# A change to a kernel

A Trainium2 kernel in Tile for eight cores. Each change is traced through the code before it is run; then its result is given, and at the end why.

## The inputs

From the reference program:

~~~python
kernel_name = 'mk_conv_preact_d2_conv_nchw256_8f5d54'
~~~

The reference program's inputs, by name, type and shape, before any split over the cores:

~~~text
x: bfloat16 [8, 256, 56, 56]
L0_conv_w1: bfloat16 [128, 256]
L0_conv_b1: bfloat16 [128]
L0_conv_w2: bfloat16 [3136, 128]
L0_conv_b2: bfloat16 [3136]
L1_conv_weight: bfloat16 [256, 256, 3, 3]
L1_conv_bias: bfloat16 [256]
L1_conv_ln_weight: bfloat16 [256]
L1_conv_ln_bias: bfloat16 [256]
~~~

## The kernel

This version passes the check below. Lines that stand in the diff are not repeated here, as marked.

~~~python
import numpy as np
from concourse import mybir
import concourse.bass as bass
from concourse.libnrt import PhysicalAddress, get_dma_mask_from_physical, logical_to_physical_core_id
BF = mybir.dt.bfloat16
F16 = mybir.dt.float16
F32 = mybir.dt.float32
ALU = mybir.AluOpType
ACT = mybir.ActivationFunctionType
# ... lines 10 to 19 stand in the diff
def _consts():
    p = np.arange(128)
    ind1 = ((p[:, None] // 4) == ((p[None, :] % 64) // 2)).astype(np.float32) / 25088.0
    indx = ((p[:, None] // 4) == (p[None, :] // 4)).astype(np.float32) / 25088.0
    ind2 = (((p[:, None] % 64) // 2) == ((p[None, :] % 64) // 2)).astype(np.float32) / 25088.0
    ident = np.eye(128, dtype=np.float32)
    ones = np.ones((128, 128), np.float32)
    return np.concatenate([ind1, indx, ind2, ident, ones], axis=1)
def _constb():
    import ml_dtypes
    p = np.arange(128)
# ... lines 31 to 85 stand in the diff
    nc = tc.nc
    out = outs[0]
    x = ins["x"][0].rearrange("c h w -> c (h w)")
    mult, add, sub, mx_, mn_ = ALU.mult, ALU.add, ALU.subtract, ALU.max, ALU.min
    ET = mybir.EngineType
    import contextlib
    stack = contextlib.ExitStack()
    with stack:
        keep = stack.enter_context(tc.sbuf_pool(name="keep", bufs=1))
        small = keep
        cst = keep.tile([128, 640], F32, name="cst")
        cstb = keep.tile([128, 192], BF, name="cstb")
        table = nc.inline_tensor(_consts())
        tableb = nc.inline_tensor(_constb())
        XS = keep.tile([128, 2, 3136], BF, name="XS", tag="xs_x1")
        gx = keep.tile([128, 1], F32, name="gx")
        gall = keep.tile([128, 8], F32, name="gall")
        ind1, indx, ind2 = cst[:, 0:128], cst[:, 128:256], cst[:, 256:384]
        identf, ones = cst[:, 384:512], cst[:, 512:640]
        ident, sel = cstb[:, 0:128], cstb[:, 128:192]
        l0 = contextlib.ExitStack()
        lp = l0.enter_context(tc.sbuf_pool(name="lp", bufs=1))
        psl = l0.enter_context(tc.psum_pool(name="psl", bufs=1))
        def wtile(dt=F32):
# ... lines 110 to 116 stand in the diff
        b1f = lp.tile([128, 1], F32, name="b1f")
        xr = keep.tile([128, 6144], BF, name="xrt", tag="xr_w")[:, 0:4 * (R0 * 56 + 2)].rearrange("p (s q) -> p s q", s=4)
        H = lp.tile([128, 4, 62, 62], BF, name="H")
        V = lp.tile([128, 4, 62, 62], BF, name="V")
# ... lines 121 to 136 stand in the diff
        lnw_b = small.tile([128, 3, 2], BF, name="lnw_b")
        lnw = small.tile([128, 3, 2], F32, name="lnw")
        xs_src = x.rearrange("(p t) q -> p (t q)", t=2)
        XSf = XS[:].rearrange("p t q -> p (t q)")
        w2g = ins["L0_conv_w2"].rearrange("(g p) r -> g p r", p=49)
        b2g = ins["L0_conv_b2"].rearrange("(g p) -> g p", p=49)
        xg = x.rearrange("(g s) q -> g s q", s=4)
        wv = ins["L1_conv_weight"].rearrange("o (g h s) a b -> h s g o (a b)", h=2, s=2)
        L = R0 * 56
        with tc.manual_schedule(engines={ET.SP, ET.Activation, ET.PE, ET.DVE, ET.Pool}):
            nc.scalar.preload_act_table_set("sqrt_and_others")
            for i in range(7):
                eng = nc.scalar if i in (1, 3) else nc.sync
                eng.dma_start(out=XSf[:, i * 896:(i + 1) * 896], in_=xs_src[:, i * 896:(i + 1) * 896])
                if i == 3:
                    nc.scalar.dma_start(out=cst[:, 0:256], in_=table[:, 0:256])
                    nc.scalar.dma_start(out=cstb[:, 0:192], in_=tableb[:, 0:192])
                    nc.scalar.dma_start(out=w1n[:], in_=ins["L0_conv_w1"][:, :])
            nc.sync.dma_start(out=w2n[:, 14:35], in_=w2g[:, 14:35])
            nc.sync.dma_start(out=xr[0:64, :, 1:1 + L], in_=xg[:, :, 0:L])
            nc.sync.dma_start(out=xr[64:128, :, 0:L], in_=xg[:, :, 0:L])
            nc.sync.dma_start(out=b1t[:], in_=ins["L0_conv_b1"].rearrange("(r o) -> r o", o=1))
            nc.sync.dma_start(out=b2t[0:64], in_=b2g)
            nc.sync.dma_start(out=b2t[64:128, 0:48], in_=b2g[:, 1:49])
            nc.sync.dma_start(out=w2n[:, 0:14], in_=w2g[:, 0:14])
            nc.sync.dma_start(out=w2n[:, 35:49], in_=w2g[:, 35:49])
            nc.sync.dma_start(out=cst[:, 256:640], in_=table[:, 256:640])
            nc.vector.memset(H[:, :, 0:3, :], 0.0)
            nc.vector.memset(H[:, :, 3:3 + R0, 0:3], 0.0)
            nc.vector.memset(H[:, :, 3:3 + R0, 58:62], 0.0)
            nc.vector.memset(H[:, :, 59:62, :], 0.0)
            nc.gpsimd.memset(XN[:, :, :, 0:3], 0.0)
            nc.gpsimd.memset(XN[:, :, :, 59:62], 0.0)
            nc.gpsimd.memset(w2T[:, 24, 64:128], 0.0)
            nc.gpsimd.memset(V[:, :, 0:2, :], 0.0)
            nc.gpsimd.memset(V[0:64, :, 2:3, :], 0.0)
            nc.gpsimd.memset(V[:, :, 59:62, :], 0.0)
            nc.gpsimd.memset(V[64:128, :, 58:59, :], 0.0)
            bst = lp.tile([128, 9, 6], F32, name="bst")
            ast = small.tile([128, 2, 3], F32, name="ast")
            for k, (a, n) in enumerate([(896, 896), (2688, 896), (4928, 448)]):
                seg = XSf[:, a:a + n]
                nc.scalar.activation(junk[:, 0:n], seg, ACT.Identity, accum_out=ast[:, 0, k:k + 1])
                nc.scalar.activation(junk[:, 0:n], seg, ACT.Square, accum_out=ast[:, 1, k:k + 1])
            dsegs = [0, 448, 1792, 2240, 3584, 4032, 4480, 5376, 5824]
            for k, a in enumerate(dsegs):
                nc.vector.bn_stats(bst[:, k, :], XSf[:, a:a + 448])
            mv = small.tile([128, 2], F32, name="mv")
            nc.vector.bn_aggr(mv[:], bst[:].rearrange("p a b -> p (a b)"))
            m2 = small.tile([128, 1], F32, name="m2")
            nc.vector.scalar_tensor_tensor(mv[:, 1:2], mv[:, 0:1], mv[:, 0:1], mv[:, 1:2], mult, add)
            asum = small.tile([128, 2], F32, name="asum")
            st = small.tile([128, 2], F32, name="st")
            nc.vector.tensor_reduce(asum[:], ast[:], AX.X, add)
            nc.vector.scalar_tensor_tensor(st[:], mv[:], 4032.0, asum[:], mult, add)
            tps = wtile(BF)
            for t in range(2):
                nc.tensor.transpose(tps[:, 0, t * 128:(t + 1) * 128], w1n[:, t::2], ident)
            nc.scalar.copy(w1T[:].rearrange("p s r -> p (s r)"), tps[:, 0, 0:256])
            def w2trans(ks):
                tp = wtile(BF)
                tpf = tp[:].rearrange("p a b -> p (a b)")
                for n, k in enumerate(ks):
                    kind, ki, kj = PAIRS[ORDER[k]]
                    for j in range(2):
                        if kind == "V" and ki == 6 and j:
                            continue
                        tap = 7 * ki + kj + j if kind == "H" else 7 * (ki + j) + 6
                        nc.tensor.transpose(tpf[:, n * 128 + j * 64:n * 128 + j * 64 + 64], w2n[:, tap, :], ident[0:64, 0:64])
                N = len(ks) * 128 - (64 if ks[-1] == 24 else 0)
                return tpf[:, 0:N], w2T[:].rearrange("p a b -> p (a b)")[:, ks[0] * 128:ks[0] * 128 + N]
            def tr(ks):
                ta, da = w2trans(ks)
                nc.scalar.copy(da, ta)
            tr(list(range(0, 4)))
            gps = wtile()
            nc.tensor.matmul(gps[:, 0, 0:2], ind1, st[:], start=True, stop=True)
            nc.tensor.matmul(gps[:, 0, 2:4], indx, st[:], start=True, stop=True)
            tr(list(range(4, 9)))
            g1 = small.tile([128, 2, 2], F32, name="g1")
            nc.vector.tensor_copy(g1[:].rearrange("p a b -> p (a b)"), gps[:, 0, 0:4])
            mean1 = g1[:, 0, 0:1]
            var1 = small.tile([128, 2], F32, name="var1")
            nc.vector.tensor_mul(var1[:], g1[:, :, 0], g1[:, :, 0])
            nc.vector.tensor_sub(var1[:], g1[:, :, 1], var1[:])
            nc.vector.tensor_scalar(var1[:], var1[:], 0.0, 1e-5, mx_, add)
            std1 = small.tile([128, 2], F32, name="std1")
            nc.scalar.activation(std1[:], var1[:], ACT.Sqrt)
            rstd1 = small.tile([128, 2], F32, name="rstd1")
            nc.vector.reciprocal(rstd1[:], std1[:])
            nmr1 = small.tile([128, 2], F32, name="nmr1")
            nc.vector.scalar_tensor_tensor(nmr1[:], g1[:, :, 0], -1.0, rstd1[:], mult, mult)
            rp, np_ = rstd1[:, 0:1], nmr1[:, 0:1]
            rx, nx = rstd1[:, 1:2], nmr1[:, 1:2]
            def xn_rows(eng, a, b):
                o = XN[:, :, a:b, 3:59]
                i = XS[:, :, a * 56:b * 56].rearrange("p t (r w) -> p t r w", w=56)
                if eng == "v":
# ... lines 235 to 251 stand in the diff
            nc.scalar.activation(H[:, 3, 3:3 + R0, 3:58], src[:, 3, :, 0:55], ACT.Identity, bias=np_, scale=rp)
            src2 = xr[:, :, 0:L].rearrange("p s (r w) -> p s r w", w=56)
            nc.gpsimd.tensor_scalar(H[0:64, :, 3:3 + R0, 58], src[0:64, :, :, 55], rp[0:64], np_[0:64], mult, add)
            nc.gpsimd.tensor_scalar(H[64:128, :, 3:3 + R0, 2], src2[64:128, :, :, 0], rp[64:128], np_[64:128], mult, add)
            nc.gpsimd.tensor_copy(b1f[:], b1t[:])
            nc.gpsimd.tensor_copy(b2f[:, 0:21].rearrange("p (a b) -> p a b", b=3), b2t[:].rearrange("p (a b) -> p a b", b=7)[:, :, 0:6:2])
            nc.gpsimd.tensor_copy(b2f[0:64, 21:25], b2t[0:64, 6:49:14])
            nc.gpsimd.tensor_copy(b2f[64:128, 21:24], b2t[64:128, 12:41:14])
# ... lines 260 to 272 stand in the diff
            pr_pool = l0.enter_context(tc.sbuf_pool(name="pr", bufs=4))
# ... lines 274 to 291 stand in the diff
                c, k = e[3], e[4]
                kind, ki, kj, r0, r1, c0, c1 = geom(c, k)
                h1 = h1s[c]
# ... lines 295 to 312 stand in the diff
                kind, ki, kj, r0, r1, c0, c1 = geom(c, k)
                if k == 0:
# ... lines 315 to 358 stand in the diff
                    xf_ = XN[sh::2].rearrange("p t r w -> p t (r w)")[:, :, a * 62:b * 62]
                    def dst(T, lo, off):
                        return T[lo:lo + 64, s_].rearrange("p t r w -> p t (r w)")[:, :, (a + 3) * 62 - off:(b + 3) * 62 - off]
                    if "H" in part:
                        nc.sync.dma_start(out=dst(H, 0, 0), in_=xf_)
                        nc.sync.dma_start(out=dst(H, 64, 1), in_=xf_)
                    if "V" in part:
                        nc.sync.dma_start(out=dst(V, 0, 0), in_=xf_)
                        nc.sync.dma_start(out=dst(V, 64, 62), in_=xf_)
            def prep_w():
                for s in range(2):
                    for h in range(2):
                        nc.sync.dma_start(out=wloc[h * 64:(h + 1) * 64, s], in_=wv[h, s])
                for j, nm in enumerate(("L1_conv_ln_weight", "L1_conv_ln_bias", "L1_conv_bias")):
                    v = ins[nm].rearrange("(g h s) -> h g s", h=2, s=2)
                    for h in range(2):
                        nc.sync.dma_start(out=lnw_b[h * 64:(h + 1) * 64, j, :], in_=v[h])
            dl = small.tile([128, 2], F32, name="dl")
            def gather(dst, src, pattern):
                with tc.collective(replica_groups=[list(range(8))], shared_outs=[dst], sems=1) as cc:
                    inc = cc.remote_dma_broadcast_einops(dst, src, remote_sem=cc.sems[0], repeat=pattern)
                    cc.wait_inc(cc.sems[0], inc, acquire=[dst])
            def wsum():
                nc.scalar.activation(junk[:, 0:576], wloc[:].rearrange("p s o t -> p (s o t)"), ACT.Abs, accum_out=wabs[:, 0:1])
            def wtot():
                dps = wtile()
                nc.tensor.matmul(dps[:, 0, 0:1], ones, wabs[:, 0:1], start=True, stop=True)
                nc.scalar.copy(ga[:], dps[:, 0, 0:1])
            def wdelta():
                nc.vector.tensor_reduce(dl[:, 1:2], gaall[:], AX.X, add)
                nc.vector.tensor_scalar(dl[:, 0:1], dl[:, 1:2], -0.7 / 589824.0, None, mult)
                nc.vector.tensor_scalar(dl[:, 1:2], dl[:, 1:2], 0.7 / 589824.0, None, mult)
                nc.vector.tensor_copy(lnw[:], lnw_b[:])
            def wtern():
                nc.vector.tensor_scalar(wgt[:], wloc[:], dl[:, 1:2], None, ALU.is_gt)
                nc.vector.tensor_scalar(wlt[:], wloc[:], dl[:, 0:1], None, ALU.is_lt)
                nc.vector.tensor_sub(wgt[:], wgt[:], wlt[:])
            def wcomb():
                q = wgt[:].rearrange("p s o (a b) -> p s b a o", b=3)
                a = [q[:, :, :, j, :] for j in range(3)]
                nc.vector.tensor_add(w02[:], a[0], a[2])
                nc.vector.tensor_add(wP[:, :, :, 1, :], w02[:], a[1])
                nc.vector.tensor_sub(wP[:, :, :, 2, :], w02[:], a[1])
# ... lines 402 to 408 stand in the diff
            n = [0]
            def at(t, f, *a):
                n[0] += 1
                evs.append((t, n[0], f, a))
# ... lines 413 to 511 stand in the diff
            gather(gall[:], gx[:], "R p f -> S p (R f)")
            gam = small.tile([128, 1], F32, name="gam")
            qi = small.tile([128, 1], F32, name="qi")
            A = small.tile([128, 2], F32, name="A")
# ... lines 516 to 536 stand in the diff
        nc.gpsimd.memset(xq[:, :, 1:57, 57:58], 1536.0)
        psc = stack.enter_context(tc.psum_pool(name="psc", bufs=4, reuse_waits="tile"))
        ep = stack.enter_context(tc.sbuf_pool(name="ep", bufs=3, reuse_waits="tile"))
        edges = [0] + [min(56, 2 * PB[k + 1] + 1) for k in range(NCH)]
        def quant(k):
            a, b = edges[k], edges[k + 1]
# ... lines 543 to 554 stand in the diff
            o = [T[j][:, :, pa:pb, :] for j in range(4)]
            for s in range(2):
                nc.vector.scalar_tensor_tensor(o[1][:, s], d[1][:, s], -3072.0, d[2][:, s], add, add)
            nc.vector.tensor_tensor(o[2], d[2], d[1], sub)
            nc.vector.tensor_tensor(o[0], d[0], d[2], sub)
            nc.vector.tensor_tensor(o[3], d[3], d[1], sub)
        def fin(k):
            a, b = 2 * PB[k] * 56, 2 * PB[k + 1] * 56
            for s in range(2):
                nc.scalar.activation(xf[:, s, a:b], x1[:, s, a:b], ACT.Identity, bias=bo[:, s:s + 1])
        def conv(k):
            pa, pb = PB[k], PB[k + 1]
            n = (pb - pa) * 56
            for so in range(2):
                bank = [psc.tile([128, 512], F32, name=f"y{u}") for u in range(2)]
                ev = [ep.tile([128, 2, 224], F16, name=f"ev{u}") for u in range(2)]
                uv = ep.tile([128, 4, 2, 56], F16, name="uv")
                for u, js in enumerate(((1, 2), (0, 3))):
                    for r, j in enumerate(js):
                        m = 0
                        for si in range(2):
                            for dx in range(3):
                                nc.tensor.matmul(bank[u][:, r * 224:r * 224 + n], wW[:, so, si, dx, j, :], T[j][:, si, pa:pb, dx:dx + 56],
                                                 start=(m == 0), stop=(m == 5), skip_group_check=True)
                                m += 1
                    nc.scalar.activation(ev[u][:, :, 0:n], bank[u][:, 0:448].rearrange("p (r c) -> p r c", r=2)[:, :, 0:n], ACT.Identity, scale=0.01 / 256.0)
                    if u == 0:
                        e4 = [ev[0][:, q, 0:n].rearrange("p (r w) -> p r w", w=56) for q in range(2)]
                        nc.vector.tensor_tensor(uv[:, 0:pb - pa, 0, :], e4[0], e4[1], add)
                        nc.vector.tensor_tensor(uv[:, 0:pb - pa, 1, :], e4[0], e4[1], sub)
                nc.vector.tensor_tensor(uv[:, 0:pb - pa], uv[:, 0:pb - pa], ev[1][:, :, 0:n].rearrange("p e (r w) -> p r e w", w=56), add)
                nc.vector.scalar_tensor_tensor(ch[k][:, so, :], uv[:, 0:pb - pa].rearrange("p r e w -> p (r e w)"), gam[:], xf[:, so, 2 * pa * 56:2 * pb * 56], mult, add)
        with tc.manual_schedule(engines={ET.Activation, ET.PE, ET.DVE}):
            quant(0)
            trans(0)
            quant(1)
            trans(1)
            fin(0)
            for k in range(NCH):
                if k + 2 < NCH:
                    quant(k + 2)
                    trans(k + 2)
                if k + 1 < NCH:
# ... lines 598 to 604 stand in the diff
                if rank != 0:
# ... lines 606 to 612 stand in the diff
                    for r in range(1, 8):
                        src = PhysicalAddress.from_phys(logical_to_physical_core_id(base + r, arm.node_id_4), node_id=arm.node_id_4)
# ... lines 615 to 623 stand in the diff
~~~

## The check

Each version is built for the chip and then run in the instruction-level simulator with its race detector on. The run must end, and the outputs must be finite and agree with the reference within bounds. A version can fail by a data race, a semaphore race, a deadlock, NaN or inf, wrong values, a read of memory that it has not written, or a refusal by the build. The simulator fills memory that was never written with NaN and refuses most reads of bytes that still belong to an earlier tile. Tile gives a tile its slot at its first write; tiles of one tag take their slots in the order in which the code first writes them, while other ready work may be reordered; a deadlock over slots is found when the kernel is built.

## Change 1, to the kernel above

~~~diff
--- before.py
+++ after.py
@@ -10,10 +10,10 @@
 AX = mybir.AxisListType
 PAIRS = [("H", ki, kj) for ki in range(7) for kj in (0, 2, 4)] + [("V", ki, 6) for ki in (0, 2, 4, 6)]
 NPAIR = len(PAIRS)
-NROW = 14
+Y0 = [0, 16, 32, 48, 56]
 NCHUNK = 4
-CHROWS = 8
-NCH = 7
+MAXR = 16
+HR = 8
 def input_shard_spec():
     ax = ("core_a", "core_b", "hbm")
     return {"x": (ax, None, None, None), "L1_conv_weight": (ax, None, None, None)}
@@ -31,55 +31,68 @@
     ident = np.eye(128, dtype=np.float32)
     sel = ((p[:, None] % 64) == np.arange(64)[None, :]).astype(np.float32)
     return np.concatenate([ident, sel], axis=1).astype(ml_dtypes.bfloat16)
-def _rows(kind, ki, y0):
+def _rows(kind, ki, c):
     kis = [ki] if kind == "H" or ki == 6 else [ki, ki + 1]
     lo = min(max(0, 3 - k) for k in kis)
     hi = max(min(56, 59 - k) for k in kis)
-    return max(lo, y0) - y0, min(hi, y0 + NROW) - y0
+    return max(lo, Y0[c]) - Y0[c], min(hi, Y0[c + 1]) - Y0[c]
 def _cols(kind, kj):
     if kind == "H":
         return (2, 56) if kj == 0 else (0, 56)
     return (0, 54)
 ORDER = [10, 6, 7, 8, 9, 11, 12, 13, 14] + [0, 1, 2, 3, 4, 5] + [15, 16, 17, 18, 19, 20] + [21, 22, 23, 24]
-R0 = 17
+R0 = 19
+T_XN = [1000, 2700, 4400]
+T_DELTA, T_TERN, T_COMB = 56000, 58000, 60000
+T_MM = [None, 77500, 114000]
+EXTRAS = sorted([(T_XN[0], 600), (T_XN[1], 600), (T_XN[2], 600), (T_DELTA, 350), (T_TERN, 800), (T_COMB, 1300),
+                 (T_MM[1], 2000), (T_MM[2], 3100)])
 def _plan():
     dve, pool = 0.0, 0.0
     todo = [[k for k in range(NPAIR)] for _ in range(NCHUNK)]
     ev = []
+    ex = list(EXTRAS)
     def cost(c, k):
         kind, ki, kj = PAIRS[ORDER[k]]
-        r0, r1 = _rows(kind, ki, c * NROW)
+        r0, r1 = _rows(kind, ki, c)
         c0, c1 = _cols(kind, kj) if k else (0, 56)
         return 4 * (r1 - r0) * (c1 - c0)
-    extra = {c: 0.0 for c in range(NCHUNK)}
     c = 0
     while c < NCHUNK:
         if not todo[c]:
             c += 1
             continue
+        while ex and dve >= ex[0][0]:
+            dve += ex.pop(0)[1]
         left = sum(cost(c, k) for k in todo[c])
         if pool <= dve:
             cc, kk = c, None
             if todo[c][0] != 0:
                 kk = todo[c][0]
                 end = dve + (left - cost(c, kk)) / 1.92
-                if pool + cost(c, kk) * 1.965 > end + 900:
+                if pool + cost(c, kk) * 1.965 > end + 300:
                     kk = None
             if kk is None and c + 1 < NCHUNK and todo[c][0] != 0:
                 cc = c + 1
                 kk = todo[cc][1] if todo[cc][0] == 0 else todo[cc][0]
             if kk is not None:
                 d = cost(cc, kk) * 1.965 + 30
-                ev.append((pool, pool + d, "P", cc, kk))
+                ev.append((pool, pool + d, "P", cc, kk, 0, 4))
                 pool += d
                 todo[cc].remove(kk)
                 continue
-            pool = max(pool, dve) + 1.0
-            if todo[c][0] != 0 and c + 1 >= NCHUNK:
-                pool = 1e9
+            if c + 1 == NCHUNK:
+                k = todo[c].pop(0)
+                d = 75 + 0.75 * cost(c, k) / 1.92
+                ev.append((dve, dve + d, "D", c, k, 0, 3))
+                st = max(pool, dve)
+                pool = st + 30 + 0.25 * cost(c, k) * 1.965
+                ev.append((st + 1, pool, "P", c, k, 3, 4))
+                dve += d
+                continue
         k = todo[c].pop(0)
         d = 75 + cost(c, k) / 1.92
-        ev.append((dve, dve + d, "D", c, k))
+        ev.append((dve, dve + d, "D", c, k, 0, 4))
         dve += d
     return ev
 def kernel(tc, ins, outs):
@@ -110,7 +123,7 @@
             n = 512 if dt == F32 else 1024
             return psl.tile([128, 2, n], dt, name="wps", tag="wps", bufs=2)
         w1n = lp.tile([128, 256], BF, name="w1n")
-        w2n = lp.tile([64, 49, 128], BF, name="w2n")
+        w2n = keep.tile([128, 6272], BF, name="w2nt", tag="w2_wa")[0:64].rearrange("p (a b) -> p a b", a=49)
         b2t = lp.tile([128, 49], BF, name="b2t")
         b1t = lp.tile([128, 1], BF, name="b1t")
         b2f = lp.tile([128, 25], F32, name="b2f")
@@ -121,16 +134,15 @@
         XN = lp.tile([128, 2, 56, 62], BF, name="XN")
         w2T = lp.tile([128, NPAIR, 128], BF, name="w2T")
         w1T = lp.tile([128, 2, 128], BF, name="w1T")
-        junk = lp.tile([128, 1568], BF, name="junk")
+        junk = lp.tile([128, 1792], BF, name="junk")
         sq1 = small.tile([128, 2, 16], F32, name="sq1")
-        mxa = lp.tile([128, 2, 784], BF, name="mxa")
-        mna = lp.tile([128, 2, 784], BF, name="mna")
+        mxa = lp.tile([128, 2, 896], BF, name="mxa")
+        mna = lp.tile([128, 2, 896], BF, name="mna")
         wloc = lp.tile([128, 2, 32, 9], BF, name="wloc")
         wgt = lp.tile([128, 2, 32, 9], BF, name="wgt")
         wlt = lp.tile([128, 2, 32, 9], BF, name="wlt")
         w02 = lp.tile([128, 2, 3, 32], BF, name="w02")
         wP = keep.tile([128, 2, 3, 4, 32], BF, name="wP")
-        wAll = keep.tile([128, 8, 768], BF, name="wAll")
         ga = keep.tile([128, 1], F32, name="ga")
         gaall = keep.tile([128, 8], F32, name="gaall")
         wabs = small.tile([128, 2], F32, name="wabs")
@@ -235,17 +247,18 @@
                     nc.vector.tensor_scalar(o, i, rx, nx, mult, add)
                 else:
                     nc.scalar.activation(o, i, ACT.Identity, bias=nx, scale=rx)
+            NH = [(Y0[c + 1] - Y0[c]) // HR for c in range(NCHUNK)]
             def h_mm(c):
                 hps = wtile()
-                for hf in range(2):
+                for hf in range(NH[c]):
                     for t in range(2):
                         for q in range(2):
-                            r = c * NROW + 7 * hf
-                            nc.tensor.matmul(hps[64 * q:64 * q + 64, hf, 0:392].rearrange("p (r w) -> p r w", w=56), w1T[:, t, 64 * q:64 * q + 64],
-                                             XN[:, t, r:r + 7, 3:59], start=(t == 0), stop=(t == 1), skip_group_check=True)
+                            r = Y0[c] + HR * hf
+                            nc.tensor.matmul(hps[64 * q:64 * q + 64, hf, 0:448].rearrange("p (r w) -> p r w", w=56), w1T[:, t, 64 * q:64 * q + 64],
+                                             XN[:, t, r:r + HR, 3:59], start=(t == 0), stop=(t == 1), skip_group_check=True)
                 return hps
-            xn_rows("v", 0, 7)
-            xn_rows("v", 7, 14)
+            xn_rows("v", 0, 8)
+            xn_rows("v", 8, 16)
             src = xr[:, :, 1:1 + L].rearrange("p s (r w) -> p s r w", w=56)
             for s in range(3):
                 nc.vector.tensor_scalar(H[:, s, 3:3 + R0, 3:58], src[:, s, :, 0:55], rp, np_, mult, add)
@@ -260,13 +273,13 @@
             nc.gpsimd.memset(b2f[64:128, 24:25], 0.0)
             nc.gpsimd.tensor_add(b2f[64:128, 10:11], b2f[64:128, 10:11], std1[64:128, 0:1])
             h_pool = l0.enter_context(tc.sbuf_pool(name="h1", bufs=2))
-            def h_ev(hps, first=False):
-                h1 = h_pool.tile([128, 2, 392], BF, name="h1")
-                for hf in range(2):
+            def h_ev(c, hps, first=False):
+                h1 = h_pool.tile([128, 2, 448], BF, name="h1")
+                for hf in range(NH[c]):
                     if first and hf:
-                        nc.vector.tensor_scalar(h1[:, hf], hps[:, hf, 0:392], b1f[:], None, add)
+                        nc.vector.tensor_scalar(h1[:, hf], hps[:, hf, 0:448], b1f[:], None, add)
                     else:
-                        nc.scalar.activation(h1[:, hf], hps[:, hf, 0:392], ACT.Identity, bias=b1f[:])
+                        nc.scalar.activation(h1[:, hf], hps[:, hf, 0:448], ACT.Identity, bias=b1f[:])
                 return h1
             x1 = keep.tile([128, 2, 3136], BF, name="x1", tag="xs_x1")
             wt_pool = l0.enter_context(tc.sbuf_pool(name="wt", bufs=6))
@@ -274,18 +287,19 @@
             pg_pool = l0.enter_context(tc.sbuf_pool(name="pg", bufs=2))
             wg_pool = l0.enter_context(tc.sbuf_pool(name="wg", bufs=2))
             plan = _plan()
+            wAll = keep.tile([128, 6272], BF, name="wAllt", tag="w2_wa")[:, 0:6144].rearrange("p (r f) -> p r f", r=8)
             wW = keep.tile([128, 6144], BF, name="wWt", tag="xr_w")[:].rearrange("p (o i x j c) -> p o i x j c", o=2, i=2, x=3, j=4)
-            h1s = {0: h_ev(h_mm(0), True)}
+            h1s = {0: h_ev(0, h_mm(0), True)}
             state = {}
             accs = {}
             def geom(c, k):
                 kind, ki, kj = PAIRS[ORDER[k]]
-                r0, r1 = _rows(kind, ki, c * NROW)
+                r0, r1 = _rows(kind, ki, c)
                 c0, c1 = _cols(kind, kj)
                 return kind, ki, kj, r0, r1, c0, c1
             def halves(r0, r1):
                 for hf in range(2):
-                    a, b = max(r0, 7 * hf), min(r1, 7 * hf + 7)
+                    a, b = max(r0, HR * hf), min(r1, HR * hf + HR)
                     if a < b:
                         yield hf, a, b
             def do_wt(e):
@@ -295,18 +309,18 @@
                 wps = wtile()
                 for hf, a, b in halves(r0, r1):
                     for q in range(2):
-                        nc.tensor.matmul(wps[64 * q:64 * q + 64, hf, (a - 7 * hf) * 56:(b - 7 * hf) * 56], w2T[:, k, 64 * q:64 * q + 64],
-                                         h1[:, hf, (a - 7 * hf) * 56:(b - 7 * hf) * 56], start=True, stop=True, skip_group_check=True)
-                wt = (wg_pool if e[2] == "P" else wt_pool).tile([128, NROW, 56], BF, name="wt" + e[2])
+                        nc.tensor.matmul(wps[64 * q:64 * q + 64, hf, (a - HR * hf) * 56:(b - HR * hf) * 56], w2T[:, k, 64 * q:64 * q + 64],
+                                         h1[:, hf, (a - HR * hf) * 56:(b - HR * hf) * 56], start=True, stop=True, skip_group_check=True)
+                wt = (wg_pool if e[2] == "P" else wt_pool).tile([128, MAXR, 56], BF, name="wt" + e[2])
                 bias = b2f[:, ORDER[k]:ORDER[k] + 1]
                 if c == 0 and k == 0:
-                    nc.scalar.activation(wt[:, 0:7, :].rearrange("p r w -> p (r w)"), wps[:, 0, 0:392], ACT.Identity, bias=bias)
-                    nc.vector.tensor_scalar(wt[:, 7:14, :].rearrange("p r w -> p (r w)"), wps[:, 1, 0:392], bias, None, add)
-                elif r0 == 0 and r1 == NROW:
-                    nc.scalar.activation(wt[:].rearrange("p (a r) w -> p a (r w)", a=2), wps[:, :, 0:392], ACT.Identity, bias=bias)
+                    nc.scalar.activation(wt[:, 0:8, :].rearrange("p r w -> p (r w)"), wps[:, 0, 0:448], ACT.Identity, bias=bias)
+                    nc.vector.tensor_scalar(wt[:, 8:16, :].rearrange("p r w -> p (r w)"), wps[:, 1, 0:448], bias, None, add)
+                elif r0 == 0 and r1 == 16:
+                    nc.scalar.activation(wt[:].rearrange("p (a r) w -> p a (r w)", a=2), wps[:, :, 0:448], ACT.Identity, bias=bias)
                 else:
                     for hf, a, b in halves(r0, r1):
-                        nc.scalar.activation(wt[:, a:b, :].rearrange("p r w -> p (r w)"), wps[:, hf, (a - 7 * hf) * 56:(b - 7 * hf) * 56], ACT.Identity, bias=bias)
+                        nc.scalar.activation(wt[:, a:b, :].rearrange("p r w -> p (r w)"), wps[:, hf, (a - HR * hf) * 56:(b - HR * hf) * 56], ACT.Identity, bias=bias)
                 state[c, k] = wt
             def do_prod(e):
                 c, k = e[3], e[4]
@@ -315,44 +329,47 @@
                     c0, c1 = 0, 56
                 wt = state[c, k]
                 on_pool = e[2] == "P"
-                P = (pg_pool if on_pool else pr_pool).tile([128, 4, NROW, 56], BF, name="pr" + e[2])
+                s0, s1 = e[5], e[6]
+                if s0 == 0:
+                    P = (pg_pool if on_pool else pr_pool).tile([128, 4, MAXR, 56], BF, name="pr" + e[2])
+                    state[c, k, "p"] = P
+                P = state[c, k, "p"]
                 plane = H if kind == "H" else V
-                y0 = c * NROW
+                y0 = Y0[c]
                 eng = nc.gpsimd if on_pool else nc.vector
-                eng.tensor_mul(P[:, :, r0:r1, c0:c1],
-                               wt[:, r0:r1, c0:c1][:, None, :, :].broadcast_to([128, 4, r1 - r0, c1 - c0]),
-                               plane[:, :, y0 + ki + r0:y0 + ki + r1, kj + c0:kj + c1])
-                state[c, k] = P
+                eng.tensor_mul(P[:, s0:s1, r0:r1, c0:c1],
+                               wt[:, r0:r1, c0:c1][:, None, :, :].broadcast_to([128, s1 - s0, r1 - r0, c1 - c0]),
+                               plane[:, s0:s1, y0 + ki + r0:y0 + ki + r1, kj + c0:kj + c1])
             def do_acc(e):
                 c, k = e[3], e[4]
                 kind, ki, kj, r0, r1, c0, c1 = geom(c, k)
                 if k == 0:
                     c0, c1 = 0, 56
-                    accs[c] = [[psl.tile([128, 512], F32, name=f"acc{sp}{hf}") for hf in range(2)] for sp in range(2)]
-                P = state.pop((c, k))
+                    accs[c] = [[psl.tile([128, 512], F32, name=f"acc{sp}{hf}") for hf in range(NH[c])] for sp in range(2)]
+                P = state.pop((c, k, "p"))
                 for hf, a, b in halves(r0, r1):
                     for sp in range(2):
                         for h in range(2):
-                            dst = accs[c][sp][hf][h * 64:(h + 1) * 64, 0:392].rearrange("p (r w) -> p r w", w=56)
-                            nc.tensor.matmul(dst[:, a - 7 * hf:b - 7 * hf, c0:c1], sel, P[:, 2 * h + sp, a:b, c0:c1],
+                            dst = accs[c][sp][hf][h * 64:(h + 1) * 64, 0:448].rearrange("p (r w) -> p r w", w=56)
+                            nc.tensor.matmul(dst[:, a - HR * hf:b - HR * hf, c0:c1], sel, P[:, 2 * h + sp, a:b, c0:c1],
                                              start=(k == 0), stop=False, skip_group_check=True)
+            def xs_(c, a=0, b=None):
+                return x1[:, :, Y0[c] * 56:Y0[c + 1] * 56]
             def do_evac(c):
                 for hf in range(2):
                     for sp in range(2):
-                        o = x1[:, sp, c * 784 + hf * 392:c * 784 + hf * 392 + 392]
-                        nc.scalar.activation(o, accs[c][sp][hf][:, 0:392], ACT.Identity, accum_out=sq1[:, 0, c * 4 + hf * 2 + sp:c * 4 + hf * 2 + sp + 1])
+                        o = x1[:, sp, Y0[c] * 56 + hf * 448:Y0[c] * 56 + hf * 448 + 448]
+                        nc.scalar.activation(o, accs[c][sp][hf][:, 0:448], ACT.Identity, accum_out=sq1[:, 0, c * 4 + hf * 2 + sp:c * 4 + hf * 2 + sp + 1])
             def do_sq(c):
-                xc = x1[:, :, c * 784:(c + 1) * 784]
-                nc.scalar.activation(junk[:].rearrange("p (s q) -> p s q", s=2), xc, ACT.Square, accum_out=sq1[:, 1, c:c + 1])
+                nc.scalar.activation(junk[:].rearrange("p (s q) -> p s q", s=2), xs_(c), ACT.Square, accum_out=sq1[:, 1, c:c + 1])
+            def halve(T, op, w):
+                nc.vector.tensor_tensor(T[:, :, 0:w], T[:, :, 0:w], T[:, :, w:2 * w], op)
             def do_mm(c):
-                xc = x1[:, :, c * 784:(c + 1) * 784]
-                if c == 1:
-                    xp = x1[:, :, 0:784]
-                    nc.vector.tensor_tensor(mxa[:], xp, xc, mx_)
-                    nc.vector.tensor_tensor(mna[:], xp, xc, mn_)
-                elif c > 1:
-                    nc.vector.tensor_tensor(mxa[:], mxa[:], xc, mx_)
-                    nc.vector.tensor_tensor(mna[:], mna[:], xc, mn_)
+                prev = xs_(0) if c == 1 else None
+                for T_, op in ((mxa, mx_), (mna, mn_)):
+                    nc.vector.tensor_tensor(T_[:], prev if c == 1 else T_[:], xs_(c), op)
+                    if c == 2:
+                        halve(T_, op, 448)
             def fill(a, b, part):
                 for sh in range(2):
                     s_ = slice(2 * sh, 2 * sh + 2)
@@ -402,7 +419,7 @@
                 nc.vector.tensor_add(wP[:, :, :, 0, :], a[0], a[0])
                 nc.vector.tensor_add(wP[:, :, :, 3, :], a[2], a[2])
             def wlay(s, h):
-                src = wAll[:].rearrange("p r (a g h s) -> p h s a r g", a=24, g=8, h=2, s=2)[:, h, s]
+                src = wAll.rearrange("p r (a g h s) -> p h s a r g", a=24, g=8, h=2, s=2)[:, h, s]
                 dst = wW.rearrange("p o i x j (h r g) -> p o h (i x j) r g", h=2, r=8)[:, s, h]
                 nc.scalar.copy(dst, src)
             evs = []
@@ -413,99 +430,98 @@
             cend = {}
             cbeg = {}
             for e in plan:
-                s0, f0, w, c, k = e
+                s0, f0, w, c, k, sa, sb = e
                 cend[c] = max(cend.get(c, 0), f0)
                 cbeg[c] = min(cbeg.get(c, 1e9), s0)
             for e in plan:
-                s0, f0, w, c, k = e
-                at(s0 - (7000 if w == "P" and s0 > 9000 else 4600), do_wt, e)
+                s0, f0, w, c, k, sa, sb = e
+                if sa == 0:
+                    at(s0 - (8000 if w == "P" and s0 > 9000 else 4800), do_wt, e)
+                    f1 = max(g[1] for g in plan if g[3:5] == e[3:5] or (g[3] == c and g[4] == 0))
+                    f1 += 0 if k == 0 else 1
+                    at(max(f1, (cend[c - 1] + 130) if c else 0) + 100, do_acc, e)
                 at(s0, do_prod, e)
-                lim = cbeg[c] if k == 0 else 0
-                at(max(f0, (cend[c - 1] + 130) if c else 0) + 100, do_acc, e)
             for c in range(NCHUNK):
                 if c < 3:
                     at(cend[c] + 120, do_evac, c)
                     at(cend[c] + 6000, do_sq, c)
-                    at(cend[c] + 5000, do_mm, c)
+                    if c:
+                        at(T_MM[c], do_mm, c)
                 if c:
                     def hh(c=c):
-                        h1s[c] = h_ev(h_mm(c))
+                        h1s[c] = h_ev(c, h_mm(c))
                     at(cbeg[c] - 9000, hh)
-            for i, (a, b) in enumerate([(14, 28), (28, 42), (42, 56)]):
-                at(1000 + 1700 * i, xn_rows, "v", a, b)
-            at(2900, fill, 0, 28, "V")
-            at(4600, fill, R0, 42, "H")
-            at(6300, fill, 42, 56, "H")
-            at(6400, fill, 28, 56, "V")
+            for i, (a, b) in enumerate([(16, 30), (30, 43), (43, 56)]):
+                at(T_XN[i], xn_rows, "v", a, b)
+            at(T_XN[0] + 1900, fill, 0, 30, "V")
+            at(T_XN[1] + 1900, fill, R0, 43, "H")
+            at(T_XN[2] + 1900, fill, 43, 56, "H")
+            at(T_XN[2] + 1950, fill, 30, 56, "V")
             at(15000, prep_w)
-            t0 = cend[0] + 3000
-            at(t0, wsum)
-            at(t0 + 1500, wtot)
-            at(t0 + 5000, gather, gaall[:], ga[:], "R p f -> S p (R f)")
-            at(t0 + 16000, wdelta)
-            at(t0 + 18000, wtern)
-            at(t0 + 20000, wcomb)
-            at(t0 + 26000, gather, wAll[:], wP[:].rearrange("p s b j o -> p (s b j o)"), "R p f -> S p R f")
+            at(40000, wsum)
+            at(41500, wtot)
+            at(44000, gather, gaall[:], ga[:], "R p f -> S p (R f)")
+            at(T_DELTA, wdelta)
+            at(T_TERN, wtern)
+            at(T_COMB, wcomb)
+            at(T_COMB + 5000, gather, wAll, wP[:].rearrange("p s b j o -> p (s b j o)"), "R p f -> S p R f")
             for i in range(4):
-                at(t0 + 45000 + 6000 * i, wlay, i // 2, i % 2)
+                at(84000 + 7000 * i, wlay, i // 2, i % 2)
             at(-1500, tr, list(range(9, 17)))
             at(800, tr, list(range(17, 25)))
             evs.sort(key=lambda z: (z[0], z[1]))
             for _, _, f, a in evs:
                 f(*a)
-            for i in range(4):
-                nc.scalar.activation(junk[:, 0:392], accs[3][i % 2][i // 2][:, 0:392], ACT.Square, accum_out=sq1[:, 1, 3 + i:4 + i])
-            for i in (2, 3, 0, 1):
-                hf, sp = divmod(i, 2)
-                o = x1[:, sp, 3 * 784 + hf * 392:3 * 784 + hf * 392 + 392]
-                nc.vector.tensor_scalar(o, accs[3][sp][hf][:, 0:392], 1.0, 0.0, mult, add, accum_out=sq1[:, 0, 12 + i:13 + i])
+            nmean = small.tile([128, 1], F32, name="nmean")
+            mm = small.tile([128, 6], F32, name="mm")
+            m4 = mm[:, 0:4].rearrange("p (a s) -> p a s", s=2)
+            nc.vector.memset(mm[:, 4:6], 1e-6)
+            eps5 = small.tile([128, 1], F32, name="eps5")
+            nc.vector.memset(eps5[:], 1e-5)
+            x3 = xs_(3)
+            for i in range(2):
+                nc.scalar.activation(junk[:, 0:448], accs[3][i][0][:, 0:448], ACT.Square, accum_out=sq1[:, 1, 3 + i:4 + i])
+                nc.vector.tensor_scalar(x3[:, 1 - i], accs[3][1 - i][0][:, 0:448], 1.0, 0.0, mult, add, accum_out=sq1[:, 0, 12 + i:13 + i])
             S = small.tile([128, 2], F32, name="S")
-            nc.vector.tensor_reduce(S[:, 0:1], sq1[:, 0, :], AX.X, add)
-            nc.vector.tensor_reduce(S[:, 1:2], sq1[:, 1, 0:7], AX.X, add)
-            x3 = x1[:, :, 3 * 784:4 * 784]
-            def mtile():
-                return wtile()
+            nc.vector.tensor_reduce(S[:, 0:1], sq1[:, 0, 0:14], AX.X, add)
+            nc.vector.tensor_reduce(S[:, 1:2], sq1[:, 1, 0:5], AX.X, add)
             spt = wtile()
             nc.tensor.matmul(spt[:, 0, 0:2], ind2, S[:], start=True, stop=True)
-            nc.vector.tensor_tensor(mxa[:], mxa[:], x3, mx_)
+            nc.vector.tensor_tensor(mxa[:, :, 0:448], mxa[:, :, 0:448], x3, mx_)
             g2 = small.tile([128, 2], F32, name="g2")
             nc.vector.tensor_copy(g2[:], spt[:, 0, 0:2])
-            var2 = small.tile([128, 1], F32, name="var2")
-            vpe = small.tile([128, 1], F32, name="vpe")
+            nv = small.tile([128, 1], F32, name="nv")
+            nr = small.tile([128, 1], F32, name="nr")
             vn = small.tile([128, 1], F32, name="vn")
-            nc.vector.scalar_tensor_tensor(var2[:], g2[:, 0:1], g2[:, 0:1], g2[:, 1:2], mult, sub)
-            nc.vector.tensor_scalar(var2[:], var2[:], -1.0, 0.0, mult, mx_)
-            nc.vector.tensor_scalar(vpe[:], var2[:], 1e-5, None, add)
-            nc.vector.reciprocal(vn[:], vpe[:])
-            nc.vector.tensor_mul(vn[:], vn[:], var2[:])
+            r1_ = small.tile([128, 1], F32, name="r1_")
+            sd2 = small.tile([128, 1], F32, name="sd2")
+            a1 = small.tile([128, 2], F32, name="a1")
+            a_c = small.tile([128, 2], F32, name="a_c")
+            b_c = small.tile([128, 2], F32, name="b_c")
+            nc.vector.scalar_tensor_tensor(nv[:], g2[:, 0:1], g2[:, 0:1], g2[:, 1:2], mult, sub)
+            nc.vector.tensor_scalar(nr[:], nv[:], 0.0, 1e-5, mn_, sub)
+            nc.vector.reciprocal(nr[:], nr[:])
+            nc.vector.scalar_tensor_tensor(vn[:], nv[:], 0.0, nr[:], mn_, mult)
             spu = wtile()
             nc.tensor.matmul(spu[:, 0, 0:1], ones, vn[:], start=True, stop=True)
-            nc.vector.tensor_tensor(mna[:], mna[:], x3, mn_)
-            vpe2 = small.tile([128, 1], F32, name="vpe2")
-            sd2 = small.tile([128, 1], F32, name="sd2")
-            nc.vector.tensor_scalar(vpe2[:], spu[:, 0, 0:1], 1.0 / 128.0, 1e-5, mult, add)
-            nc.vector.tensor_mul(vpe2[:], vpe2[:], vpe[:])
-            nc.scalar.activation(sd2[:], vpe2[:], ACT.Sqrt)
-            mm = small.tile([128, 2, 2], F32, name="mm")
-            def halve(T, op, w):
-                nc.vector.tensor_tensor(T[:, :, 0:w], T[:, :, 0:w], T[:, :, w:2 * w], op)
-            halve(mxa, mx_, 392)
-            a_c = small.tile([128, 2], F32, name="a_c")
-            b_c = small.tile([128, 2], F32, name="b_c")
-            nmean = small.tile([128, 1], F32, name="nmean")
+            nc.scalar.activation(r1_[:], nr[:], ACT.Sqrt, scale=-1.0)
+            nc.scalar.activation(sd2[:], spu[:, 0, 0:1], ACT.Sqrt, bias=eps5[:], scale=1.0 / 128.0)
             nc.vector.tensor_scalar(nmean[:], g2[:, 0:1], -1.0, None, mult)
+            nc.vector.tensor_tensor(mna[:, :, 0:448], mna[:, :, 0:448], x3, mn_)
+            nc.vector.tensor_scalar(a1[:], lnw[:, 0, :], r1_[:], None, mult)
             nc.vector.reciprocal(sd2[:], sd2[:])
-            nc.vector.tensor_scalar(a_c[:], lnw[:, 0, :], sd2[:], None, mult)
-            halve(mxa, mx_, 196)
+            halve(mxa, mx_, 224)
+            halve(mna, mn_, 224)
+            nc.vector.tensor_scalar(a_c[:], a1[:], sd2[:], None, mult)
+            halve(mxa, mx_, 112)
+            halve(mna, mn_, 112)
             nc.vector.scalar_tensor_tensor(b_c[:], a_c[:], nmean[:], lnw[:, 1, :], mult, add)
-            halve(mna, mn_, 392)
-            halve(mna, mn_, 196)
-            nc.vector.tensor_reduce(mm[:, 0, :], mxa[:, :, 0:196], AX.X, mx_)
-            nc.vector.tensor_reduce(mm[:, 1, :], mna[:, :, 0:196], AX.X, mn_)
-            nc.vector.tensor_tensor(mm[:], mm[:], a_c[:, None, :].broadcast_to([128, 2, 2]), mult)
-            nc.vector.tensor_tensor(mm[:], mm[:], b_c[:, None, :].broadcast_to([128, 2, 2]), add)
+            nc.vector.tensor_reduce(m4[:, 0, :], mxa[:, :, 0:112], AX.X, mx_)
+            nc.vector.tensor_reduce(m4[:, 1, :], mna[:, :, 0:112], AX.X, mn_)
+            nc.vector.tensor_tensor(m4, m4, a_c[:, None, :].broadcast_to([128, 2, 2]), mult)
+            nc.vector.tensor_tensor(m4, m4, b_c[:, None, :].broadcast_to([128, 2, 2]), add)
             cand = small.tile([128, 1], F32, name="cand")
-            nc.vector.tensor_reduce(cand[:], mm[:].rearrange("p a b -> p (a b)"), AX.X, mx_, apply_absolute_value=True)
+            nc.vector.tensor_reduce(cand[:], mm[:, 0:5], AX.X, mx_, apply_absolute_value=True)
             spv = wtile()
             nc.tensor.matmul(spv[:, 0, 0:128], cand[:].broadcast_to([128, 128]), identf, start=True, stop=True)
             nc.vector.tensor_reduce(gx[:], spv[:, 0, 0:128], AX.X, mx_)
@@ -516,21 +532,21 @@
             B = small.tile([128, 2], F32, name="B")
             bo = small.tile([128, 2], F32, name="bo")
             nc.vector.tensor_scalar(bo[:], lnw[:, 2, :], mean1, None, add)
+            nc.vector.tensor_scalar(a1[:], a_c[:], 128.0, None, mult)
+            nc.vector.tensor_scalar(b_c[:], b_c[:], 128.0, None, mult)
             nc.vector.tensor_reduce(gam[:], gall[:], AX.X, mx_)
-            nc.vector.tensor_scalar(qi[:], gam[:], 1e-6, 1.0 / 128.0, mx_, mult)
-            nc.vector.reciprocal(qi[:], qi[:])
-            nc.vector.tensor_scalar(A[:], a_c[:], qi[:], None, mult)
+            nc.vector.reciprocal(qi[:], gam[:])
+            nc.vector.tensor_scalar(A[:], a1[:], qi[:], None, mult)
             nc.vector.tensor_scalar(B[:], b_c[:], qi[:], 1536.0, mult, add)
-            nc.vector.tensor_scalar(gam[:], gam[:], 1e-6, None, mx_)
         l0.close()
         cp = stack.enter_context(tc.sbuf_pool(name="cp", bufs=1, reuse_waits="tile"))
         xq = cp.tile([128, 2, 58, 58], F16, name="xq")
         T = [cp.tile([128, 2, 28, 58], F16, name=f"T{j}") for j in range(4)]
         xf = cp.tile([128, 2, 3136], BF, name="xf")
-        PB = [0, 2, 6, 10, 14, 18, 22, 26, 28]
+        PB = [0, 3, 7, 11, 15, 19, 22, 25, 28]
         NCH = len(PB) - 1
         ch = [cp.tile([128, 2, (PB[k + 1] - PB[k]) * 112], BF, name=f"ch{k}") for k in range(NCH)]
-        land = [cp.tile([128, 7, 2, (PB[k + 1] - PB[k]) * 112], BF, name=f"land{k}") for k in range(NCH)]
+        land = [[cp.tile([128, 7, (PB[k + 1] - PB[k]) * 112], BF, name=f"land{k}{so}") for so in range(2)] for k in range(NCH)]
         nc.gpsimd.memset(xq[:, :, 0:1, :], 1536.0)
         nc.gpsimd.memset(xq[:, :, 57:58, :], 1536.0)
         nc.gpsimd.memset(xq[:, :, 1:57, 0:1], 1536.0)
@@ -543,12 +559,15 @@
             for s in range(2):
                 o = xq[:, s, 1 + a:1 + b, 1:57]
                 i = x1[:, s, a * 56:b * 56].rearrange("p (r w) -> p r w", w=56)
-                if k == 0:
+                if k == 0 and s == 0:
                     nc.vector.tensor_scalar(o, i, A[:, s:s + 1], B[:, s:s + 1], mult, add)
                 else:
                     nc.scalar.activation(o, i, ACT.Identity, bias=B[:, s:s + 1], scale=A[:, s:s + 1])
-            q = xq[:, :, 1 + a:1 + b, 1:57]
-            nc.vector.tensor_scalar(q, q, 1408.0, 1664.0, mx_, mn_)
+                if k == 0:
+                    nc.vector.tensor_scalar(o, o, 1408.0, 1664.0, mx_, mn_)
+            if k:
+                q = xq[:, :, 1 + a:1 + b, 1:57]
+                nc.vector.tensor_scalar(q, q, 1408.0, 1664.0, mx_, mn_)
         def trans(k):
             pa, pb = PB[k], PB[k + 1]
             d = [xq[:, :, 2 * pa + j:2 * pb + j - 1:2, :] for j in range(4)]
@@ -598,7 +617,7 @@
                     fin(k + 1)
                 conv(k)
         ov = out.rearrange("b (g h s) y x -> b h g s (y x)", h=2, s=2)
-        with tc.collective(replica_groups=[list(range(8))], shared_outs=[l[:] for l in land], sems=NCH) as cc:
+        with tc.collective(replica_groups=[list(range(8))], shared_outs=[l[:] for pr in land for l in pr], sems=2 * NCH) as cc:
             for arm in tc.SwitchCoreId([ET.Pool, ET.SP], n=128):
                 rank = arm.logical % 8
                 base = arm.logical - rank
@@ -606,7 +625,8 @@
                     dst = PhysicalAddress.from_phys(logical_to_physical_core_id(base, arm.node_id_4), node_id=arm.node_id_4)
                     mask = get_dma_mask_from_physical(arm.pa.phys, dst.phys)
                     for k in range(NCH):
-                        cc.remote_dma(land[k][:, rank - 1], ch[k][:], remote_sem=cc.sems[k], pid=dst.pnc, routing_id=dst.rid, dma_engine_mask=mask)
+                        for so in range(2):
+                            cc.remote_dma(land[k][so][:, rank - 1], ch[k][:, so], remote_sem=cc.sems[2 * k + so], pid=dst.pnc, routing_id=dst.rid, dma_engine_mask=mask)
                 else:
                     cc.wait_entry_barrier(synchronizes=[])
                     tot = 0
@@ -615,9 +635,9 @@
                         tot += bin(get_dma_mask_from_physical(src.phys, arm.pa.phys)).count('1')
                     for k in range(NCH):
                         a, b = 2 * PB[k] * 56, 2 * PB[k + 1] * 56
-                        for h in range(2):
-                            nc.sync.dma_start(out=ov[0, h, :, :, a:b], in_=ch[k][h * 64:(h + 1) * 64])
-                        cc.wait_inc(cc.sems[k], tot, acquire=[land[k][:]])
-                        for h in range(2):
-                            for sp in range(2):
-                                nc.sync.dma_start(out=ov[1:8, h, :, sp, a:b].rearrange("r g q -> g r q"), in_=land[k][h * 64:(h + 1) * 64, :, sp])
+                        for so in range(2):
+                            for h in range(2):
+                                nc.sync.dma_start(out=ov[0, h, :, so, a:b], in_=ch[k][h * 64:(h + 1) * 64, so])
+                            cc.wait_inc(cc.sems[2 * k + so], tot, acquire=[land[k][so][:]])
+                            for h in range(2):
+                                nc.sync.dma_start(out=ov[1:8, h, :, so, a:b].rearrange("r g q -> g r q"), in_=land[k][so][h * 64:(h + 1) * 64])
~~~

### Trace

Step 1. Hunks in order.
- Constants and `_plan`: four chunks from `Y0 = [0,16,32,48,56]`, half height `HR = 8`, `R0 = 19`. `T_*` times are now fixed numbers, and events carry a slice range.
- Tiles: `w2n` and `wAll` share tag `w2_wa`. `junk`, `mxa`, `mna`, `h1`, `wt` and `pr` grow to 16-row sizes.
- `h_mm`, `h_ev`, `do_wt`, `do_prod`, `do_acc`, `do_evac`: 448-column halves, `NH[c]`, split products under `state[c,k,"p"]`.
- `do_mm`: moves from `cend[c] + 5000` to `T_MM[c]`, with a halving for c = 2.
- Tail: chunk 3 statistics, `sq1` columns, new `[128,1]` scalars, `mm` of six columns.
- Output: `PB`, `land[k][so]`, `sems=2 * NCH`.

Step 2. Shapes. Y0 gives rows 16, 16, 16, 8, so `NH = [2,2,2,1]`. A half is 448 fp32 = 1792 B, inside a 2 KiB bank. PSUM: two `wps` slots of two banks plus four `acc` names make 8 banks. In chunk 3, `halves` yields only hf 0, so neither the unwritten `h1[:, 1]` nor a missing acc tile is touched.

Step 3. Space. The l0 pools grow by 448 + 896 + 448 + 1792 + 5376 = 8960 B, while the shared slot saves about 12 KB. In the later phase `keep` grows by some 256 B and `land` keeps its total. The shown tiles come to roughly 202 KB per partition in either phase, against about 212,800 B, so no shortage appears.

Step 4. Does the first chunk find its H rows? It reads up to `ki + r1` = 6 + 16 = 22, and `H[:, s, 3:3 + R0]` fills to row 22. XN rows 16 to 43 are written at 1000 and 2700. `h_mm(1)` comes much later (step 5). These close.

Step 5. The event times follow from running `_plan`. A D item costs 75 + cost/1.92 and a P item 30 + 1.965·cost. Full 16-row items cost 3584 (56 columns: D 1941.7, P 7072.6) or 3456 (54 columns: D 1875, P 6821).
- Chunk 0: D k0 ends 1941.7; +600 gives 2541.7. P k1 runs 0 to 6397, P k4 to 13218, k9 to 18765, k13 to 24958, k17 to 32030. The pool then looks ahead to chunk 1 k1, so `cbeg[1]` = 32030. DVE ends k24 at 38484.
- Chunk 1: P takes k2, k6, k11, k15, k19 (to 73711), then chunk 2 k1. DVE runs 19 items plus extras 350, 800, 1300. `cend[1]` is 77292.
- Chunk 2: D k0 ends 79234, +2000 = 81234. P takes k2, k7, k12, k16 (to 108571) and k21 (to 115392). DVE: k20 ends 110026, k22 111901, k23 113776, k24 115651. So `cend[2]` is about 115651.

Step 6. Split products. Chunk 3 opens at 115651 with the 3100 extra, giving 118751, and k0 is split. D takes slices 0:3 at 118751 and P takes 3:4 at 118752, so `state[c, k, "p"]` exists when the second part reads it. `do_acc` is placed at the later end plus 100, and other k come at least 1 later than k0. This order closes.

Step 7. Slots. Could `do_wt` for the pool in chunk 3, emitted 8000 early, stall ACT in a cycle? For k10 (start 126214, emitted 118214) the `wg` slot needs the product of k2. That product's `pg` slot needs the accumulation of chunk 2 k16, emitted long before. For k19 (emitted 124342) the product of k10 needs the accumulation of k2, emitted at 123314, ahead of it on PE. No cycle arises.

Step 8. `do_mm` against `do_evac`. `at(cend[c] + 120, do_evac, c)` writes `x1[:, sp, Y0[c]*56 + ...]`, and `at(T_MM[c], do_mm, c)` reads `xs_(c)`. For c = 1, evacuation falls at 77412 and `do_mm` at 77500: correct by 88. For c = 2, evacuation falls at 115771 while `T_MM[2]` is 114000. After `evs.sort`, `do_mm(2)` is called first.

Step 9. Is that an arithmetic slip in the hand run? An independent bound settles it. Evacuation before 114000 needs `cend[2]` ≤ 113880. Chunks 0 to 2 cost 83776 + 2·88192 = 260160. DVE has 113880 less extras of 6250, less about 57·75 = 4275, i.e. 103355 ns, or about 198,400 units. The pool has at most about 57,700 units. The sum, about 256,100, falls short of 260160 even with perfect packing. The inversion stands.

Step 10. What does `do_mm(2)` read? `nc.vector.tensor_tensor(T_[:], ..., xs_(c), op)` takes x1 columns 1792 to 2688. The only writer of those columns is `do_evac(2)`, not yet issued. A dependency tracker sees the read first and then a write after it, so it makes the evacuation wait for the read rather than the reverse. x1 has tag `xs_x1`, the slot that held `XS`, with `bufs=1`. Only chunks 0 and 1 of x1 are written by then, and the read columns still carry XS bytes from the input load. This holds on every schedule, since the evacuation waits for the read.

Step 11. Remaining places. `sq1` row 0 uses columns 0 to 11 from evacuations and 12 and 13 from the tail, reduced as 0:14. Row 1 uses 0 to 2 and 3 and 4, reduced as 0:5. The two tail engines read different acc tiles within each turn. `mm[:, 4:5]` is memset before the reduce over 0:5. `land[k][so]` with semaphore `2 * k + so` pairs sender and waiter one to one. `wAll` takes the w2n slot after the last transposes, placed at 800, long before its gather.

Step 12. Weighing. The build side shows no refusal. The certain fault is `do_mm(2)` reading chunk 2 of x1 before its evacuation, from bytes still belonging to XS. The simulator should refuse that read. Wrong maxima in `mxa`, hence a wrong scale, would be the consequence only if it were let through. The forecast is a failure by a read of memory this tile has not written.

Verdict before the run: it reads memory that it has not written, or goes out of bounds (chance of passing: 7 in 100).

### Result

The version read memory that it had not written, or went out of bounds.

~~~text
concourse.bass_interp.WorkerFailure: Worker process crashed during simulation: 1 (exit code 1), 2 (exit code 1), 3 (exit code 1), 4 (exit code 1), 5 (exit code 1), 6 (exit code 1), 7 (exit code 1), 8 (exit code 1)
Worker 1 raised RuntimeError: Attempt to read data for sbuf tensor x1_252 (id: 47) accessed memory that's potentially conflicting with
- XS_101 (line 113, id: 8)
(The other workers' errors are in this exception's `raised`, and on stderr.)
~~~

## Trying a fix

Steps 8 to 10 found this fault. The message's `x1_252` is the tile `do_mm(2)` reads at 114000, and `XS_101` is the earlier `xs_x1` tile still owning columns 1792 to 2688. A repair must place `do_mm(c)` after `do_evac(c)`, whatever `T_MM` says.

~~~diff
--- before.py
+++ after.py
@@ -447,5 +447,5 @@
                     at(cend[c] + 6000, do_sq, c)
                     if c:
-                        at(T_MM[c], do_mm, c)
+                        at(max(T_MM[c], cend[c] + 121), do_mm, c)
                 if c:
                     def hh(c=c):
~~~

`do_mm(2)` moves to about 115772, one past its evacuation and before the first chunk 3 product at 118751, while `do_mm(1)` stays at 77500. `_plan` is untouched. DVE now waits there for ACT, but the chunk 2 products and accumulations behind that evacuation are emitted earlier, so no cycle is expected. No tile grows. What remains is a fault the early refusal hid, in the new tail or the split landing buffers. Chance of passing: 85 in 100.

The patched version passed the check.

The pass confirms that calling `do_mm(2)` after `do_evac(2)` removes the refusal; the patched version was not run on a chip. The patch cures the fault and keeps the plan, the fixed time of `do_mm(1)` and the halving in `do_mm(2)`. The `max` changes only c = 2, by the recounted plan. `EXTRAS` still books that work at 114000, but `_plan` charges it after chunk 2, at about 115651, so no other line needs mending. The split landing buffers passed only together with the rest.

## Why change 1 failed

Tile turns program order into dependencies, so a read called before its writer does not wait for it; the later write waits for the read. The stated check refuses most reads of bytes that still belong to an earlier tile. The earlier kernel's `at(cend[c] + 5000, do_mm, c)` tied the read to the evacuation at `cend[c] + 120`.

The refusal is the simulator's. By the code, a run without it would fold old `XS` bytes into `mxa` and `mna` and omit chunk 2, so the range behind `gam` can be wrong (not run).

The trace in hindsight. The forecast was right, by the real cause. Steps 8 and 10 decided it. Recounted, the plan agrees to within rounding: about 38483, 77292 and 115650 for the first three chunk ends. The bound in step 9 agrees too, about 256,100 units against 260160.

Step 3 gives its total of roughly 202 KB without the sum; its growth figure of 8960 B recounts. The result settles space and slot cycles for the failing version as far as the build: the kernel reached the simulator. The tail and output steps lie beyond the failure; that the patched version passes, with only the line that places `do_mm` changed, supports them under the check.

To carry over. When a change replaces a time derived from a producer's end, such as `cend[c] + 5000`, by a constant in a list sorted by time, compute the producer's planned end for every trip and check that each reader still sorts after its writer.
